# A change to a kernel

A Trainium2 kernel in Tile for eight cores. Each change is traced through the code before it is run; then its result is given, and at the end why.

## The inputs

From the reference program:

~~~python
kernel_name = 'mk_adj_preln_d2_adj_r2_bd4ff5'
~~~

The reference program's inputs, by name, type and shape, before any split over the cores:

~~~text
x: bfloat16 [16, 512, 128]
adj: bfloat16 [512, 512]
L0_gnn_Wg0: bfloat16 [128, 128]
L0_gnn_bg0: bfloat16 [128]
L0_gnn_Wg1: bfloat16 [128, 128]
L0_gnn_bg1: bfloat16 [128]
L0_gnn_Wih: bfloat16 [4, 512, 128]
L0_gnn_Whh: bfloat16 [4, 512, 128]
L0_gnn_bih: bfloat16 [4, 512]
L0_gnn_bhh: bfloat16 [4, 512]
L1_gnn_W1: bfloat16 [256, 128]
L1_gnn_b1: bfloat16 [256]
L1_gnn_g1: bfloat16 [256]
L1_gnn_be1: bfloat16 [256]
L1_gnn_W2: bfloat16 [128, 256]
L1_gnn_b2: bfloat16 [128]
L1_gnn_g2: bfloat16 [128]
L1_gnn_be2: bfloat16 [128]
~~~

## The kernel

This version passes the check below.

~~~python
import concourse.tile as tile
from concourse import bass, mybir
from concourse.masks import make_identity
BF = mybir.dt.bfloat16
F32 = mybir.dt.float32
ACT = mybir.ActivationFunctionType
ALU = mybir.AluOpType
AX = mybir.AxisListType
NB = 2
T = 512
D = 128
EPS = 1e-5
GROUPS = [list(range(8))]
SLOT_GATE = [1, 0, 2, 3]
def input_shard_spec() -> dict[str, tuple]:
    return {"x": (("core_a", "core_b", "hbm"), None, None)}
def kernel(tc: tile.TileContext, ins: dict, outs: list) -> None:
    nc = tc.nc
    out = outs[0]
    V, S, G, PE = nc.vector, nc.scalar, nc.gpsimd, nc.tensor
    with tc.sbuf_pool(name="cst", bufs=1) as cst, tc.sbuf_pool(name="wk", bufs=2) as wk, tc.psum_pool(
        name="ps", bufs=4
    ) as pp:
        def big():
            return pp.tile([128, 2, 512], F32, name="big")
        xt = cst.tile([128, NB, 4, D], BF, name="xt")
        nc.sync.dma_start(out=xt[:], in_=ins["x"][:].rearrange("b (p c) f -> p b c f", c=4))
        adj = cst.tile([128, 4, T], BF, name="adj")
        nc.scalar.dma_start(out=adj[:], in_=ins["adj"][:].rearrange("(i p) s -> p i s", p=128))
        wg = cst.tile([128, 2, D], BF, name="wg")
        nc.sync.dma_start(out=wg[:, 0, :], in_=ins["L0_gnn_Wg0"][:, :])
        nc.sync.dma_start(out=wg[:, 1, :], in_=ins["L0_gnn_Wg1"][:, :])
        wih = cst.tile([128, 4, 4, D], BF, name="wih")
        nc.scalar.dma_start(out=wih[:], in_=ins["L0_gnn_Wih"][:].rearrange("l (g p) h -> p l g h", p=128))
        whh = cst.tile([128, 3, 4, D], BF, name="whh")
        nc.sync.dma_start(out=whh[:], in_=ins["L0_gnn_Whh"][1:4].rearrange("l (g p) h -> p l g h", p=128))
        w1 = cst.tile([128, 2, D], BF, name="w1")
        nc.sync.dma_start(out=w1[:], in_=ins["L1_gnn_W1"][:].rearrange("(i p) d -> p i d", p=128))
        w2 = cst.tile([128, 256], BF, name="w2")
        nc.sync.dma_start(out=w2[:], in_=ins["L1_gnn_W2"][:, :])
        bgr = cst.tile([1, 2, D], BF, name="bgr")
        nc.sync.dma_start(out=bgr[:, 0, :], in_=ins["L0_gnn_bg0"][:].unsqueeze(0))
        nc.sync.dma_start(out=bgr[:, 1, :], in_=ins["L0_gnn_bg1"][:].unsqueeze(0))
        bl = cst.tile([4, 2, 4, D], BF, name="bl")
        nc.scalar.dma_start(out=bl[:, 0], in_=ins["L0_gnn_bih"][:].rearrange("l (g j) -> g l j", g=4))
        nc.scalar.dma_start(out=bl[:, 1], in_=ins["L0_gnn_bhh"][:].rearrange("l (g j) -> g l j", g=4))
        gb = cst.tile([128, 6], BF, name="gb")
        nc.sync.dma_start(out=gb[:, 0:2], in_=ins["L1_gnn_g1"][:].rearrange("(i p) -> p i", p=128))
        nc.sync.dma_start(out=gb[:, 2:4], in_=ins["L1_gnn_be1"][:].rearrange("(i p) -> p i", p=128))
        nc.sync.dma_start(out=gb[:, 4:5], in_=ins["L1_gnn_g2"][:].unsqueeze(1))
        nc.sync.dma_start(out=gb[:, 5:6], in_=ins["L1_gnn_be2"][:].unsqueeze(1))
        identf = cst.tile([128, 128], F32, name="identf")
        make_identity(nc, identf[:])
        ident = cst.tile([128, 128], BF, name="ident")
        V.tensor_copy(ident[:], identf[:])
        idh = cst.tile([128, 128], BF, name="idh")
        V.tensor_scalar(idh[:], identf[:], 0.5, None, ALU.mult)
        idq = cst.tile([128, 128], BF, name="idq")
        V.tensor_scalar(idq[:], identf[:], 0.25, None, ALU.mult)
        neghalf = cst.tile([128, 8], F32, name="neghalf")
        G.memset(neghalf[:], -0.5)
        ones = cst.tile([128, 512], BF, name="ones")
        G.memset(ones[:], 1.0)
        onehot = cst.tile([4, 4, 256], BF, name="onehot")
        for s in range(4):
            g = SLOT_GATE[s]
            V.tensor_copy(onehot[:, s, :], ident[0:4, g : g + 1].to_broadcast([4, 256]))
        bscale = cst.tile([4, 1], F32, name="bscale")
        V.tensor_scalar(bscale[:], identf[0:4, 2:3], 0.5, 0.5, ALU.mult, ALU.add)
        bias = cst.tile([4, 4, D], BF, name="bias")
        blf = cst.tile([4, 4, D], F32, name="blf")
        V.tensor_tensor(blf[:], bl[:, 0], bl[:, 1], ALU.add)
        V.tensor_scalar(bias[:], blf[:], bscale[:], None, ALU.mult)
        def rstd_of(st, n, extra=None):
            mv = wk.tile([128, n, 2], F32, name="mv")
            for k in range(n):
                V.bn_aggr(mv[:, k, :], st[:, k, :])
            ve = wk.tile([128, n], F32, name="ve")
            V.tensor_scalar(ve[:], mv[:, :, 1], EPS, None, ALU.add)
            r = wk.tile([128, n], F32, name="rstd")
            G.tensor_tensor(r[:], ve[:], neghalf[:, 0:n], ALU.pow)
            return mv, r
        h0 = cst.tile([128, NB, 4, D], BF, name="h0")
        for b in range(NB):
            st = wk.tile([128, 4, 6], F32, name="st")
            for c in range(4):
                V.bn_stats(st[:, c, :], xt[:, b, c, :])
            mv, r = rstd_of(st, 4)
            for c in range(4):
                V.tensor_scalar(h0[:, b, c, :], xt[:, b, c, :], mv[:, c, 0:1], r[:, c : c + 1], ALU.subtract, ALU.mult)
            V.tensor_scalar(h0[:, b], h0[:, b], 0.0, None, ALU.max)
        adjT = cst.tile([128, 4, T], BF, name="adjT")
        for cc in range(2):
            ps = big()
            for c2 in range(2):
                c = 2 * cc + c2
                for i in range(4):
                    PE.matmul(ps[:, c2, 128 * i : 128 * i + 128], lhsT=adj[:, i, c::4], rhs=ident[:], start=True, stop=True)
            S.activation(adjT[:, 2 * cc : 2 * cc + 2, :], ps[:], ACT.Copy)
        ps = big()
        for c in range(4):
            PE.matmul(ps[0:1, 0, :], lhsT=ones[:, 0:1], rhs=adjT[:, c, :], start=c == 0, stop=c == 3)
        rsum = cst.tile([1, T], BF, name="rsum")
        V.tensor_copy(rsum[:], ps[0:1, 0, :])
        wihT = cst.tile([128, 4, 4, D], BF, name="wihT")
        whhT = cst.tile([128, 3, 4, D], BF, name="whhT")
        def wtrans(dst, src, hh):
            ps = big()
            for s in range(4):
                g = SLOT_GATE[s]
                m = (idh if g == 2 else idq) if hh else (ident if g == 2 else idh)
                PE.matmul(ps[:, 0, 128 * s : 128 * s + 128], lhsT=src[:, g, :], rhs=m[:], start=True, stop=True)
            S.activation(dst.rearrange("p s j -> p (s j)"), ps[:, 0, :], ACT.Copy)
        wtrans(wihT[:, 0], wih[:, 0], False)
        hA = [cst.tile([128, T], BF, name=f"hA{b}") for b in range(NB)]
        for b in range(NB):
            ps = big()
            for c in range(4):
                PE.matmul(ps[:, 0, :], lhsT=h0[:, b, c, :], rhs=adjT[:, c, :], start=c == 0, stop=c == 3)
            ag = wk.tile([128, T], BF, name="ag")
            V.tensor_copy(ag[:], ps[:, 0, :])
            ps2 = big()
            PE.matmul(ps2[:, 0, :], lhsT=bgr[:, 0, :], rhs=rsum[:], start=True, stop=False)
            PE.matmul(ps2[:, 0, :], lhsT=wg[:, 0, :], rhs=ag[:], start=False, stop=True)
            h1 = wk.tile([128, T], BF, name="h1")
            S.activation(h1[:], ps2[:, 0, :], ACT.Relu)
            ps3 = big()
            for c in range(4):
                PE.matmul(ps3[:, 0, 128 * c : 128 * c + 128], lhsT=h1[:, c::4], rhs=wg[:, 1, :], start=True, stop=True)
            m1 = wk.tile([128, 4, D], BF, name="m1")
            V.tensor_copy(m1[:].rearrange("p c f -> p (c f)"), ps3[:, 0, :])
            ps4 = big()
            PE.matmul(ps4[:, 0, :], lhsT=bgr[:, 1, :], rhs=rsum[:], start=True, stop=False)
            for c in range(4):
                PE.matmul(ps4[:, 0, :], lhsT=m1[:, c, :], rhs=adjT[:, c, :], start=False, stop=c == 3)
            S.activation(hA[b][:], ps4[:, 0, :], ACT.Relu)
        for l in range(1, 4):
            wtrans(wihT[:, l], wih[:, l], True)
            wtrans(whhT[:, l - 1], whh[:, l - 1], True)
        ps = big()
        w1T = cst.tile([128, 2, D], BF, name="w1T")
        w2T = cst.tile([128, 2, D], BF, name="w2T")
        for i in range(2):
            PE.matmul(ps[:, 0, 128 * i : 128 * i + 128], lhsT=w1[:, i, :], rhs=ident[:], start=True, stop=True)
        for i in range(2):
            PE.matmul(ps[:, 0, 256 + 128 * i : 384 + 128 * i], lhsT=w2[:, 128 * i : 128 * i + 128], rhs=ident[:], start=True, stop=True)
        V.tensor_copy(w1T[:].rearrange("p i f -> p (i f)"), ps[:, 0, 0:256])
        V.tensor_copy(w2T[:].rearrange("p i f -> p (i f)"), ps[:, 0, 256:512])
        def step(l, x_ap, h_ap, C, N, W, out_ap, nm):
            first = h_ap is None
            slots = [1, 2, 3] if first else [0, 1, 2, 3]
            s0 = slots[0]
            ps = big()
            pv = ps[:].rearrange("p a n -> p (a n)")[:, 0 : 4 * W].rearrange("p (s n) -> p s n", s=4)
            perbank = 512 // W
            for a in range(4 // perbank):
                lo, hi = max(a * perbank, s0), (a + 1) * perbank
                PE.matmul(pv[:, lo:hi, 0:N], lhsT=bias[:, l, :], rhs=onehot[:, lo:hi, 0:N], start=True, stop=False, skip_group_check=True)
            for s in slots:
                PE.matmul(pv[:, s, 0:N], lhsT=wihT[:, l, s, :], rhs=x_ap, start=False, stop=first, skip_group_check=True)
            if not first:
                for s in slots:
                    PE.matmul(pv[:, s, 0:N], lhsT=whhT[:, l - 1, s, :], rhs=h_ap, start=False, stop=True, skip_group_check=True)
            t = wk.tile([128, 4, W], BF, name="t" + nm)
            S.activation(t[:, s0:4, 0:N], pv[:, s0:4, 0:N], ACT.Tanh)
            Cn = wk.tile([128, W], BF, name="C" + nm)
            if first:
                V.scalar_tensor_tensor(Cn[:, 0:N], t[:, 1, 0:N], 1.0, t[:, 2, 0:N], ALU.add, ALU.mult)
            else:
                u = wk.tile([128, W], BF, name="u" + nm)
                V.scalar_tensor_tensor(u[:, 0:N], t[:, 1, 0:N], 1.0, t[:, 2, 0:N], ALU.add, ALU.mult)
                v = wk.tile([128, W], BF, name="v" + nm)
                V.scalar_tensor_tensor(v[:, 0:N], t[:, 0, 0:N], 1.0, C[:, 0:N], ALU.add, ALU.mult)
                V.scalar_tensor_tensor(Cn[:, 0:N], v[:, 0:N], 0.5, u[:, 0:N], ALU.mult, ALU.add)
            tcn = wk.tile([128, W], BF, name="k" + nm)
            S.activation(tcn[:, 0:N], Cn[:, 0:N], ACT.Tanh, scale=0.5)
            V.scalar_tensor_tensor(out_ap, t[:, 3, 0:N], 1.0, tcn[:, 0:N], ALU.add, ALU.mult)
            return Cn
        hB = [cst.tile([128, T], BF, name=f"hB{b}") for b in range(NB)]
        hD = [cst.tile([128, 128], BF, name=f"hD{b}") for b in range(NB)]
        for half in range(2):
            for b in range(NB):
                sl = slice(256 * half, 256 * half + 256)
                step(0, hA[b][:, sl], None, None, 256, 256, hB[b][:, sl], f"p1{b}")
        for l, win, N, W in ((1, 2, 256, 256), (2, 3, 170, 256), (3, 4, 128, 128)):
            Cs = [None, None]
            hs = [None, None]
            for j in range(win):
                for b in range(NB):
                    xin = hB[b][:, j : win * (N - 1) + j + 1 : win]
                    last = j == win - 1
                    if not last:
                        hn = wk.tile([128, W], BF, name=f"h{l}{b}")
                        hout = hn[:, 0:N]
                    else:
                        hout = xin if l < 3 else hD[b][:]
                    Cs[b] = step(l, xin, hs[b], Cs[b], N, W, hout, f"{l}{b}")
                    hs[b] = hout
        cs = wk.tile([128, 4], F32, name="rs")
        dg = wk.tile([128, 4], F32, name="dg")
        junk = wk.tile([128, 128], F32, name="junk")
        V.tensor_reduce(cs[:], adj[:], AX.X, ALU.add)
        for i in range(4):
            V.tensor_tensor(junk[:], adj[:, i, 128 * i : 128 * i + 128], identf[:], ALU.mult)
            V.tensor_reduce(dg[:, i : i + 1], junk[:], AX.X, ALU.add)
        ps = big()
        for j in range(4):
            for i in range(4):
                PE.matmul(ps[:, 0, j : j + 1], lhsT=adj[:, i, 128 * j : 128 * j + 128], rhs=ones[:, 0:1], start=i == 0, stop=i == 3)
        deg = wk.tile([128, 4], F32, name="deg")
        V.tensor_tensor(deg[:], ps[:, 0, 0:4], cs[:], ALU.add)
        V.tensor_tensor(deg[:], deg[:], dg[:], ALU.subtract)
        V.tensor_scalar(deg[:], deg[:], 1.0, None, ALU.add)
        dinv = cst.tile([128, 4], F32, name="dinv")
        G.tensor_tensor(dinv[:], deg[:], neghalf[:, 0:4], ALU.pow)
        ps = big()
        dgm = wk.tile([128, 4, 128], F32, name="dgm")
        for i in range(4):
            V.tensor_scalar(dgm[:, i, :], identf[:], dinv[:, i : i + 1], None, ALU.mult)
        onesf = cst.tile([128, 1], F32, name="onesf")
        G.memset(onesf[:], 1.0)
        for i in range(4):
            PE.matmul(ps[0:1, 0, 128 * i : 128 * i + 128], lhsT=onesf[:], rhs=dgm[:, i, :], start=True, stop=True)
        drow = wk.tile([1, 512], F32, name="drow")
        V.tensor_copy(drow[:], ps[0:1, 0, :])
        ps = big()
        for c in range(4):
            PE.matmul(ps[:, 0, c : c + 1], lhsT=drow[0:1, c::4], rhs=onesf[0:1, :], start=True, stop=True)
        dinvc = cst.tile([128, 4], F32, name="dinvc")
        V.tensor_copy(dinvc[:], ps[:, 0, 0:4])
        an = wk.tile([128, 4, T], BF, name="an")
        for i in range(4):
            V.tensor_scalar(an[:, i, :], adj[:, i, :], dinv[:, i : i + 1], None, ALU.mult)
            V.scalar_tensor_tensor(
                an[:, i, 128 * i : 128 * i + 128], identf[:], dinv[:, i : i + 1], an[:, i, 128 * i : 128 * i + 128], ALU.mult, ALU.add
            )
        ahT = cst.tile([128, 4, T], BF, name="ahT")
        for cc in range(2):
            ps = big()
            for c2 in range(2):
                c = 2 * cc + c2
                for i in range(4):
                    PE.matmul(ps[:, c2, 128 * i : 128 * i + 128], lhsT=an[:, i, c::4], rhs=ident[:], start=True, stop=True)
            V.tensor_copy(ahT[:, 2 * cc : 2 * cc + 2, :], ps[:])
        x2 = cst.tile([128, NB, 4, D], F32, name="x2")
        f = cst.tile([128, NB, 4, D], BF, name="f")
        for b in range(NB):
            ps = big()
            for c in range(4):
                src = hB[b][:, c::4] if c < 3 else hD[b][:]
                PE.matmul(ps[:, 0, 128 * c : 128 * c + 128], lhsT=src, rhs=idh[:], start=True, stop=True)
            V.tensor_tensor(x2[:, b].rearrange("p c f -> p (c f)"), ps[:, 0, :], xt[:, b].rearrange("p c f -> p (c f)"), ALU.add)
            st = wk.tile([128, 4, 6], F32, name="st")
            for c in range(4):
                V.bn_stats(st[:, c, :], x2[:, b, c, :])
            mv, r = rstd_of(st, 4)
            r2 = wk.tile([128, 4], F32, name="r2")
            V.tensor_tensor(r2[:], r[:], dinvc[:], ALU.mult)
            for c in range(4):
                V.tensor_scalar(f[:, b, c, :], x2[:, b, c, :], mv[:, c, 0:1], r2[:, c : c + 1], ALU.subtract, ALU.mult)
            V.tensor_scalar(f[:, b], f[:, b], 0.0, None, ALU.max)
        st1 = cst.tile([128, 2, NB, 6], F32, name="st1")
        zps = []
        for b in range(NB):
            ps = big()
            for c in range(4):
                PE.matmul(ps[:, 0, :], lhsT=f[:, b, c, :], rhs=ahT[:, c, :], start=c == 0, stop=c == 3)
            ag = wk.tile([128, T], BF, name="ag")
            S.activation(ag[:], ps[:, 0, :], ACT.Copy)
            z = big()
            for i in range(2):
                PE.matmul(z[:, i, :], lhsT=w1T[:, i, :], rhs=ag[:], start=True, stop=True)
            for i in range(2):
                V.bn_stats(st1[:, i, b, :], z[:, i, :])
            zps.append(z)
        def exchange(mine, n, nm):
            every = cst.tile([128, 8, n], F32, name="every" + nm)
            with tc.collective(replica_groups=GROUPS, shared_outs=[every[:]], sems=1) as cc:
                (recv,) = cc.sems
                inc = cc.remote_dma_broadcast_einops(every[:], mine, remote_sem=recv, repeat="R p f -> S p R f")
                cc.wait_inc(recv, inc, acquire=[every[:]])
            return every
        ev1 = exchange(st1[:].rearrange("p i b k -> p (i b k)"), 24, "1")
        def bn_coef(recs, gcol, bcol, nm):
            n = len(recs)
            mv = wk.tile([128, n, 2], F32, name="bmv" + nm)
            for i, rec in enumerate(recs):
                tmp = wk.tile([128, 16, 6], F32, name="btmp")
                V.tensor_copy(tmp[:].rearrange("p (r b) k -> p r b k", b=2), rec)
                V.bn_aggr(mv[:, i, :], tmp[:].rearrange("p r k -> p (r k)"))
            ve = wk.tile([128, n], F32, name="bve" + nm)
            V.tensor_scalar(ve[:], mv[:, :, 1], EPS, None, ALU.add)
            rr = wk.tile([128, n], F32, name="brr" + nm)
            G.tensor_tensor(rr[:], ve[:], neghalf[:, 0:n], ALU.pow)
            sc = wk.tile([128, n], F32, name="bsc" + nm)
            V.tensor_tensor(sc[:], rr[:], gcol, ALU.mult)
            sh = wk.tile([128, n], F32, name="bsh" + nm)
            V.tensor_tensor(sh[:], mv[:, :, 0], sc[:], ALU.mult)
            V.tensor_tensor(sh[:], bcol, sh[:], ALU.subtract)
            return sc, sh
        e1 = ev1[:].rearrange("p r (i b k) -> p r i b k", i=2, b=NB)
        sc1, sh1 = bn_coef([e1[:, :, i] for i in range(2)], gb[:, 0:2], gb[:, 2:4], "1")
        st2 = cst.tile([128, NB, 6], F32, name="st2")
        ops = []
        for b in range(NB):
            hh = wk.tile([128, 2, T], BF, name="hh")
            for i in range(2):
                S.activation(hh[:, i, :], zps[b][:, i, :], ACT.Relu, bias=sh1[:, i : i + 1], scale=sc1[:, i : i + 1])
            po = big()
            for i in range(2):
                PE.matmul(po[:, 0, :], lhsT=w2T[:, i, :], rhs=hh[:, i, :], start=i == 0, stop=i == 1)
            V.bn_stats(st2[:, b, :], po[:, 0, :])
            ops.append(po)
        ev2 = exchange(st2[:].rearrange("p b k -> p (b k)"), 12, "2")
        e2 = ev2[:].rearrange("p r (b k) -> p r b k", b=NB)
        sc2, sh2 = bn_coef([e2], gb[:, 4:5], gb[:, 5:6], "2")
        y = cst.tile([128, NB, 4, D], BF, name="y")
        for b in range(NB):
            yT = wk.tile([128, T], BF, name="yT")
            S.activation(yT[:], ops[b][:, 0, :], ACT.Identity, bias=sh2[:], scale=sc2[:])
            ps = big()
            for c in range(4):
                PE.matmul(ps[:, 0, 128 * c : 128 * c + 128], lhsT=yT[:, c::4], rhs=ident[:], start=True, stop=True)
            V.tensor_tensor(y[:, b].rearrange("p c f -> p (c f)"), ps[:, 0, :], x2[:, b].rearrange("p c f -> p (c f)"), ALU.add)
        yall = cst.tile([128, 8, NB * 4 * D], BF, name="yall")
        with tc.collective(replica_groups=GROUPS, shared_outs=[yall[:]], sems=1) as cc:
            (recv,) = cc.sems
            inc = cc.remote_dma_broadcast_einops(
                yall[:], y[:].rearrange("p b c f -> p (b c f)"), remote_sem=recv, repeat="R p f -> S p R f"
            )
            cc.wait_inc(recv, inc, acquire=[yall[:]])
        nc.sync.dma_start(
            out=out[:].rearrange("(r b) (p c) f -> p r b (c f)", r=8, c=4),
            in_=yall[:].rearrange("p r (b e) -> p r b e", b=NB),
        )
~~~

## The check

Each version is built for the chip and then run in the instruction-level simulator with its race detector on. The run must end, and the outputs must be finite and agree with the reference within bounds. A version can fail by a data race, a semaphore race, a deadlock, NaN or inf, wrong values, a read of memory that it has not written, or a refusal by the build. The simulator fills memory that was never written with NaN and refuses most reads of bytes that still belong to an earlier tile. Tile gives a tile its slot at its first write; tiles of one tag take their slots in the order in which the code first writes them, while other ready work may be reordered; a deadlock over slots is found when the kernel is built.

## Change 1, to the kernel above

~~~diff
--- before.py
+++ after.py
@@ -1,5 +1,6 @@
 import concourse.tile as tile
 from concourse import bass, mybir
+from concourse.libnrt import PhysicalAddress, get_dma_mask_from_physical, logical_to_physical_core_id
 from concourse.masks import make_identity
 BF = mybir.dt.bfloat16
 F32 = mybir.dt.float32
@@ -323,13 +324,30 @@
                 PE.matmul(ps[:, 0, 128 * c : 128 * c + 128], lhsT=yT[:, c::4], rhs=ident[:], start=True, stop=True)
             V.tensor_tensor(y[:, b].rearrange("p c f -> p (c f)"), ps[:, 0, :], x2[:, b].rearrange("p c f -> p (c f)"), ALU.add)
         yall = cst.tile([128, 8, NB * 4 * D], BF, name="yall")
+        ov = out[:].rearrange("(r b) (p c) f -> p r b (c f)", r=8, c=4)
         with tc.collective(replica_groups=GROUPS, shared_outs=[yall[:]], sems=1) as cc:
             (recv,) = cc.sems
-            inc = cc.remote_dma_broadcast_einops(
-                yall[:], y[:].rearrange("p b c f -> p (b c f)"), remote_sem=recv, repeat="R p f -> S p R f"
-            )
-            cc.wait_inc(recv, inc, acquire=[yall[:]])
-        nc.sync.dma_start(
-            out=out[:].rearrange("(r b) (p c) f -> p r b (c f)", r=8, c=4),
-            in_=yall[:].rearrange("p r (b e) -> p r b e", b=NB),
-        )
+            for arm in tc.SwitchCoreId([mybir.EngineType.Pool]):
+                lg = arm.logical
+                rank = lg % 8
+                node = arm.node_id_4
+                if rank == 0:
+                    n = 0
+                    for r in range(1, 8):
+                        ps_ = logical_to_physical_core_id(lg + r, node, trn_type="TRN2")
+                        n += bin(get_dma_mask_from_physical(ps_, arm.pa.phys)).count("1")
+                    cc.wait_entry_barrier(synchronizes=[yall[:]])
+                    cc.wait_inc(recv, n, acquire=[yall[:]])
+                else:
+                    p0 = logical_to_physical_core_id(lg - rank, node, trn_type="TRN2")
+                    pa = PhysicalAddress.from_phys(p0, node_id=node)
+                    cc.remote_dma(
+                        yall[:, rank, :],
+                        y[:].rearrange("p b c f -> p (b c f)"),
+                        remote_sem=recv,
+                        pid=pa.pnc,
+                        routing_id=pa.rid,
+                        dma_engine_mask=get_dma_mask_from_physical(arm.pa.phys, p0),
+                    )
+        nc.scalar.dma_start(out=ov[:, 0], in_=y[:].rearrange("p b c f -> p b (c f)"))
+        nc.sync.dma_start(out=ov[:, 1:8], in_=yall[:, 1:8].rearrange("p r (b e) -> p r b e", b=NB))
~~~

### Trace

1. The hunks in order.
- A new import brings in `PhysicalAddress`, `get_dma_mask_from_physical` and `logical_to_physical_core_id`.
- `ov` names the old output rearrangement, with dims p, r, b, (c f).
- The broadcast into `yall` is removed, together with `cc.wait_inc(recv, inc, acquire=[yall[:]])`, which every core executed.
- `tc.SwitchCoreId([mybir.EngineType.Pool])` gives each core an arm. Rank 0 computes `n`, waits the entry barrier and waits `recv`. The other ranks each issue one `remote_dma` to rank 0.
- The single output DMA becomes two: `ov[:, 0]` from `y` on the Activation queue, and `ov[:, 1:8]` from `yall[:, 1:8]` on the SP queue. Both stand outside the switch.
- No pool tag, PSUM tile or SBUF tile is added. The only semaphore that the changed lines name is `recv`.

2. Shapes. `yall` is [128, 8, 1024] in BF, since NB * 4 * D = 2 * 4 * 128 = 1024. `yall[:, rank, :]` is [128, 1024], and `y` rearranged as "p b c f -> p (b c f)" is [128, 1024]. The remote copy therefore matches: 2048 bytes a partition. `ov[:, 1:8]` is [128, 7, 2, 512], and `yall[:, 1:8]` split with b=2 gives [128, 7, 2, 512], which also matches.

3. The first output DMA. `ov[:, 0]` is [128, 2, 512], and its source, `y` rearranged as "p b c f -> p b (c f)", is [128, 2, 512] too. Element counts are equal, 1024 per partition, and the order is b, then c, then f on both sides. The old output DMA used b explicitly on the source.

4. Addressing for the gather. On rank 1, `lg - rank` is the group's logical core 0. On rank 4 it is `lg - 4`, and on rank 7 `lg - 7`, the same core. Each passes `pa.pnc` and `pa.rid` for that core and writes slots 1, 4 and 7. The seven slots are disjoint, each 2048 bytes wide at byte offset 2048 * rank, so two arrivals do not overlap at rank 0.

5. The count. Does rank 0 wait for as many increments as arrive? For r = 1 it forms `get_dma_mask_from_physical(ps_, arm.pa.phys)` with sender r first and itself second. Sender 1 forms `get_dma_mask_from_physical(arm.pa.phys, p0)`, also sender first and root second. The same pair recurs for r = 4 and r = 7, so the masks agree. `n` sums the set bits of seven masks, which is the total if each selected engine adds one to `recv`. The Trainium skill's page on DMA says that each participating engine posts a +1 after its data. The helper's exact remote increment is not printed, but the total is the full sum for all seven, so no partial fill can satisfy it if that unit holds.

6. The start of the remote writes. Can a sender land in rank 0's `yall` while something else uses those bytes? `cst` has bufs=1, `yall` has its own name, and no earlier line writes or reads it. Rank 0 calls `cc.wait_entry_barrier(synchronizes=[yall[:]])`; the senders call nothing by that name. Whether `remote_dma` waits for the root's ready signal is inside the builder. No earlier access to the bytes is printed that could collide, so this is not followed to a fault.

7. Reuse and sources. `y` is written by both `V.tensor_tensor` calls before the collective, is read by the remote copy or by the Activation DMA, and is not rewritten. Read against read of this SBUF tile by these DMAs is harmless. On rank 0, slot 0 of `yall` is never filled, but the output takes rank 0's rows from `y`, and `yall[:, 1:8]` excludes slot 0. On rank 0 the SP read follows the acquire of `yall` after `n`. Rank 0's output is complete.

8. Now the same closing lines on rank 4. The arm issues one copy whose destination is `yall[:, 4, :]` on core 0. What writes rank 4's own `yall`? No core names rank 4 as destination: every `pid` comes from `p0`. The removed broadcast was the sole writer of the local `yall` on cores 1 to 7. `cc.wait_inc` is in the rank 0 arm alone. Yet `nc.sync.dma_start(out=ov[:, 1:8], in_=yall[:, 1:8]...)` is outside the switch and runs on rank 4, reading 7 * 2048 = 14336 bytes a partition that no instruction has written. The suspicion stands for ranks 1, 4 and 7 alike.

9. Its consequence. The simulator fills unwritten memory with NaN, so those seven cores either stop at the read or carry NaN into rows 2 to 15 of their own `out`. They also put their own `y` into `ov[:, 0]`, which is correct only on rank 0. The one circumstance that would spare the version is a check that takes only rank 0's output and lets an unwritten source pass through a DMA. No printed line says so; the previous code completed the output on every core.

10. Weighing. Shapes, slot offsets and the two sides of `n` agree. The read in step 8 occurs on every schedule on seven cores, with no line supplying the bytes. The barrier in step 6 is only a possible trouble. The forecast is a read of never-written `yall` on cores 1 to 7, with moderate doubt because rank 0 alone ends with a complete, ordered result.

Verdict before the run: it reads memory that it has not written, or goes out of bounds (chance of passing: 42 in 100).

### Result

The version read memory that it had not written, or went out of bounds.

~~~text
concourse.bass_interp.WorkerFailure: Worker process crashed during simulation: 2 (exit code 1), 3 (exit code 1), 4 (exit code 1), 5 (exit code 1), 6 (exit code 1), 7 (exit code 1)
Worker 2 raised RuntimeError: Attempt to read data for sbuf tensor yall_970 (id: 202) accessed memory that's uninitialized
(The other workers' errors are in this exception's `raised`, and on stderr.)
~~~

## Trying a fix

Step 8 found this fault. The uninitialized `yall_970` of worker 2 is its local `yall`, read by the unconditional `ov[:, 1:8]` DMA; the crash list names 2 to 7. Both output DMAs belong in the root's arm, on Pool, the engine that the switch names.

~~~diff
--- before.py
+++ after.py
@@ -339,4 +339,6 @@
                     cc.wait_entry_barrier(synchronizes=[yall[:]])
                     cc.wait_inc(recv, n, acquire=[yall[:]])
+                    nc.gpsimd.dma_start(out=ov[:, 0], in_=y[:].rearrange("p b c f -> p (b c f)"))
+                    nc.gpsimd.dma_start(out=ov[:, 1:8], in_=yall[:, 1:8].rearrange("p r (b e) -> p r b e", b=NB))
                 else:
                     p0 = logical_to_physical_core_id(lg - rank, node, trn_type="TRN2")
@@ -350,4 +352,2 @@
                         dma_engine_mask=get_dma_mask_from_physical(arm.pa.phys, p0),
                     )
-        nc.scalar.dma_start(out=ov[:, 0], in_=y[:].rearrange("p b c f -> p b (c f)"))
-        nc.sync.dma_start(out=ov[:, 1:8], in_=yall[:, 1:8].rearrange("p r (b e) -> p r b e", b=NB))
~~~

Cores 1 to 7 no longer read `yall`; rank 0 reads slots 1 to 7 after the count announced in its arm. The main risk is that cores 1 to 7 now leave `out` unwritten, which fails if the check takes their output. Ordinary DMAs inside the collective's arm and the unproved unit of `n` are further risks. The gather's aim suggests that the root's output counts. Chance of passing: 57 in 100.

The patched version passed the check.

The run confirms the cure of the read; the patched version was not run on a chip. It also shows that `out` left unwritten on cores 1 to 7 is accepted. "Both output DMAs belong in the root's arm" overstates: for this fault only the `ov[:, 1:8]` line had to move, since `y` is written on every core. The patch gives up the separate Activation and SP queues for the output.

## Why change 1 failed

The deciding rule, that bytes must be written before they are read, comes from the check and the message. Before the change, `cc.remote_dma_broadcast_einops` filled all eight slots of `yall` on every core, and the output DMA waited for the declared count, so that read was safe everywhere. A wait would not have helped the other ranks, since it supplies no data.

On a chip (not run) the old line would copy stale SBUF bytes into those cores' `out` rows; whether anyone uses them is not printed.

The trace in hindsight. Step 8 decided it, with the right cause. Its figure holds, 7 * 2048 = 14336 bytes, and so do step 9's rows 2 to 15 of `out`, since r = 1 to 7 covers two each. The crash list bears out six of the forecast's seven cores: it leaves out worker 8, core 7, whose code makes the same read, and the message does not say why.

Step 7 is loose where it has `y` read by the remote copy or by the Activation DMA: on ranks 1 to 7 both read it, which is harmless.

Step 1 is loose: it has every core execute the old `cc.wait_inc` and rank 0 wait on `recv`, but that call only declares the count, and it is the later read of `yall` that waits for it. The patch's copy into `ov[:, 0]` has unequal ranks, [128, 2, 512] from the 2-D [128, 1024], and the patched version passes with them, on the Pool queue. Step 5 rested on the helper's unprinted increment and step 6 on the builder's unprinted handshake; both constructions also stand in the patched version. Step 9 named one sparing circumstance with two halves. The message denies the half in which an unwritten source passes. The other half fits the pass of the patched version, which writes `out` on rank 0 alone.

To carry over. When an all-to-all broadcast becomes a gather to one core, check every later read of the gathered buffer that stands outside the per-core switch: the other cores still execute it, and their copy has lost its writer.
